# A change to a kernel

A Trainium2 kernel in raw Bass. Each change is traced through the code before it is run; then its result is given, and at the end why.

## The inputs

From the reference program:

~~~python
kernel_name = 'mk_xattn_ffn_d4_seqx_r8_530e8c'
~~~

The reference program's inputs, by name, type and shape:

~~~text
x: float32 [4, 256, 256]
itok_BxS_13_99985: int32 [4, 256]
ctx_2048: float32 [4, 256, 256]
L0_ffn_w1: float32 [682, 256]
L0_ffn_w3: float32 [682, 256]
L0_ffn_w2: float32 [256, 682]
L1_xattn_w: float32 [256]
L1_xattn_u: float32 [256]
L1_ffn_gate_weight: float32 [64, 256]
L1_ffn_inv_mapping: int32 [8, 8]
L1_ffn_mask_up_W: float32 [8, 256, 8]
L1_ffn_gate_W: float32 [8, 176, 256]
L1_ffn_gate_qa: float32 [8, 8, 8, 256]
L1_ffn_gate_qb: float32 [8, 8, 176, 8]
L1_ffn_gate_scale: float32 [8, 176]
L1_ffn_up_W: float32 [8, 176, 256]
L1_ffn_up_qa: float32 [8, 8, 8, 256]
L1_ffn_up_qb: float32 [8, 8, 176, 8]
L1_ffn_up_scale: float32 [8, 176]
L1_ffn_down_W: float32 [8, 256, 176]
L1_ffn_down_qa: float32 [8, 8, 8, 176]
L1_ffn_down_qb: float32 [8, 8, 256, 8]
L1_ffn_down_scale: float32 [8, 256]
L1_ffn_sh_gate_W: float32 [352, 256]
L1_ffn_sh_up_W: float32 [352, 256]
L1_ffn_sh_down_W: float32 [256, 352]
L2_xattn_Wq: float32 [256, 256]
L2_xattn_bq: float32 [256]
L2_xattn_Wkv: float32 [256, 512]
L2_xattn_bkv: float32 [512]
L2_xattn_Wp: float32 [256, 256]
L2_xattn_bp: float32 [256]
L2_ffn_w1: float32 [704, 256]
L2_ffn_w2: float32 [704, 256]
L2_ffn_w3: float32 [256, 704]
L3_xattn_Wq: float32 [256, 256]
L3_xattn_Wg: float32 [256, 256]
L3_xattn_bg: float32 [256]
L3_xattn_Wkv: float32 [512, 256]
L3_xattn_Wo: float32 [256, 256]
L3_ffn_gate_w: float32 [1024, 256]
L3_ffn_up_w: float32 [1024, 256]
L3_ffn_down_w: float32 [256, 1024]
~~~

## The kernel

This version passes the check below. Parts that the changes do not touch are left out, as marked.

~~~python
from contextlib import ExitStack
import math
import concourse.bass as bass
from concourse import mybir
ALU = mybir.AluOpType
ACT = mybir.ActivationFunctionType
AX = mybir.AxisListType
F32 = mybir.dt.float32
BF16 = mybir.dt.bfloat16
I32 = mybir.dt.int32
F32R = mybir.dt.float32r
P = 128
D = 256
# ... lines 14 to 17 left out
TT = TOK // P
# ... lines 19 to 42 left out
def build(nc, a, out, stop=None):
# ... lines 44 to 47 left out
    with ExitStack() as ctx:
# ... lines 49 to 52 left out
        ps = ctx.enter_context(nc.psum_tensor("ps", [P, 8, 512], F32))
# ... lines 54 to 153 left out
                qbT=c([P]), qb_restT=c([PACK]),
                dqaT=c([64]), dqa_restT=c([64]), dT=c([D]), packT=c([D])))
        def part_weights(b):
            b.update(mainT=c([2, 2 * KC * P], F32R), restT=c([2, KC * PACK], F32R), qaT=c([2, KC * P], F32R))
        part_weights(slots[1])
        assert c.at / 256 <= 75.5
        tern_tmp2 = Cut(45.0625)([6 * D])
        c = Cut(0)
        wk = dict(w=c([KC]), u=c([KC]), wb=c([SEQ]), o=c([BATCH, SEQ + 1]), p=c([BATCH, SEQ + 1]),
                  q=c([BATCH, SEQ + 1]), e1=c([BATCH, SEQ]), e2=c([BATCH, SEQ]), ev=c([BATCH, SEQ]),
                  no=c([BATCH, SEQ]), e3=c([BATCH, SEQ]), e4=c([BATCH, SEQ]), num=c([BATCH, SEQ]),
                  den=c([BATCH, SEQ]))
        c = Cut(0)
        masked = Cut(0)([2, 2, TOK], F32R)
        rt = dict(mx=c([TT]), sum=c([TT]), e=c([TT, NE]), sc=c([TT, NE + 2]), top=c([TT, 8]),
                  mr=c([TT, NE + 2]), wd=c([TT, NE]), wdT=c([TOK]), fl=c([TT, NE]), fm=c([TT, NE]),
                  gmx=c([TT * NF]), gt=c([TT, GATES]))
        moe = dict(xe=xc[:, 0], s=xc[:, 1], h=sq[:, 0, :], pack=sq[:, 1, :], wr=act_buf[:, :, :], sr=hid_buf[:, :, :],
                   aw=c([HALF]), xe_parts=c([TH, 2, KC, HALF], F32R))
        part_weights(slots[0])
        assert c.at / 256 <= 45.25
        c = Cut(0)
        q_s = c([HEADS, TOK], BF16)
        k_s = c([HEADS, TOK], BF16)
        v_tok = c([TT, D], BF16)
        q_tok = c([TT, D])
        k_tok = c([TT, D])
        at_q3 = c.at / 256
        q3 = c([TT, HEADS, 3, HD], BF16)
        k3 = c([TT, HEADS, 3, HD], BF16)
        v_t = xc[:, :, :, :].rearrange("p h k t -> p (h k t)").rearrange("p (k t) -> p k t", k=KC)
        vn_t = sq[:, :, :].rearrange("p k t -> p (k t)").bitcast(BF16).rearrange("p (k t) -> p k t", k=KC)
        k_end = c.at / 256
        att_small = dict(amax=c([TT * HEADS]), inv=c([TT * HEADS]), sq=c([TT, HEADS]), sk=c([TT * HEADS]),
                         z=c([TT, HEADS]), rz=c([HEADS]), nm=c([2]), bias=c([2]), sv=c([KC]), vinv=c([KC]),
                         vmax=c([KC]), bvp=c([KC]), bpp=c([KC]), vout=c([KC]))
        bq_row = c([D], parts=1)
        bk_row = c([D], parts=1)
        wkv2 = act_buf[:, :, :]
        wq2 = hid_buf[:, 0, :].rearrange("p (k n) -> p k n", k=KC)
        wp2 = hid_buf[:, 1, :].rearrange("p (k n) -> p k n", k=KC)
        assert c.at / 256 <= late_at
        c2 = Cut(at_q3)
        att_e = xc[:, :, :, :].rearrange("p h k t -> p h (k t)")
        att_p = c2([2, TOK], BF16)
        att_pt = c2([4, TT, P], BF16)
        assert c2.at / 256 <= k_end
        o_tok, o_t = q_tok, k_tok.rearrange("p a b -> p (a b)").rearrange("p (k t) -> p k t", k=KC)
        c = Cut(0)
        wt_l2 = [c([KC, H2], F32R), c([KC, H2], F32R), c([6, D], F32R)]
        lx_nat = [c([KC, D]), c([KC, D]), c([KC, D]), c([4, D])]
        lx_t = [c([KC, D]), c([KC, D]), c([KC, D]), c([KC, 2 * D])]
        c3 = Cut(c.at / 256)
        xn_parts["l2"] = [c3([KC, TOK], F32R) for _ in range(2)]
        hid_parts["l2"] = c3([3, 2, HALF], F32R)
        assert c3.at / 256 <= late_at
        kf = c([TT, D])
        v1 = c([TT, KC, P + 1])
        lx_min = c([2, D])
        lx_exp = c([2, D])
        bd = c([BATCH, KC, P])
        dd = c([BATCH, KC, P])
        bg = c([KC])
        lx_qmin = c([2, KC, SEQ])
        lx_q = c([2, KC, SEQ])
        lx_gate = c([2, KC, SEQ])
        lx_den = c([KC, SEQ])
        lx_o = c([2, KC, SEQ])
        wt_l3 = [c([KC, H3]), c([KC, H3]), c([8, D])]
        assert c.at / 256 <= late_at
        c = Cut(0)
        mxq = c([8 * D])
        mx_s = c([2, 64])
        xn_tok = c([TT, D])
# ... lines 228 to 234 stand in the diff
        const_ready = sem("const_ready")
        load = {n: sem("load_" + n) for n in ("ctx", "x", "tid", "l0", "l1", "mu", "wku", "inv", "moe0", "moe1",
                                               "l2x", "l2", "l3x", "bg", "l3")}
        turned, evac_act, evac_dve = sem("turned"), sem("evac_act"), sem("evac_dve")
        weights_fixed = sem("weights_fixed")
        x_ready = sem("x_ready")
        ln_mean, ln_xc, ln_sq, ln_var, ln_sd, ln_diag, ln_rows, xn_ready = (sem(n) for n in (
            "ln_mean", "ln_xc", "ln_sq", "ln_var", "ln_sd", "ln_diag", "ln_rows", "xn_ready"))
        hid_ready, act_ready, gated, hid_used, y_ready = (sem(n) for n in (
            "hid_ready", "act_ready", "gated", "hid_used", "y_ready"))
        xn_high, xn_low, hid_high, hid_low = (sem(n) for n in ("xn_high", "xn_low", "hid_high", "hid_low"))
        tern_part, tern_sum = sem("tern_part"), sem("tern_sum")
        mx_step = sem("mx_step")
        exp_in, exp_out = sem("exp_in"), sem("exp_out")
        rt_logits, rt_wd, rt_wdt, rt_wdt_sb, rt_flat, rt_gt, rt_gatest, rt_gates_sb = (sem(n) for n in (
            "rt_logits", "rt_wd", "rt_wdt", "rt_wdt_sb", "rt_flat", "rt_gt", "rt_gatest", "rt_gates_sb"))
        moe_masked, moe_fixed, moe_turn_a, moe_turn_d, moe_ev_act, moe_ev_dve, slots_clear = (sem(n) for n in (
            "moe_masked", "moe_fixed", "moe_turn_a", "moe_turn_d", "moe_ev_act", "moe_ev_dve", "slots_clear"))
        moe_xh, moe_xl, moe_high = sem("moe_xh"), sem("moe_xl"), sem("moe_high")
        (moe_mu, moe_wrm, moe_srm, moe_xe, moe_wr, moe_sr, moe_a, moe_aw, moe_h, moe_s, moe_sm, moe_hg, moe_ad,
         moe_awd, moe_y, moe_x) = (sem(n) for n in (
             "moe_mu", "moe_wrm", "moe_srm", "moe_xe", "moe_wr", "moe_sr", "moe_a", "moe_aw", "moe_h", "moe_s",
             "moe_sm", "moe_hg", "moe_ad", "moe_awd", "moe_y", "moe_x"))
        pj_ready, pj_used, v_ready, qk_split, head_turned, head_copied = (sem(n) for n in (
            "pj_ready", "pj_used", "v_ready", "qk_split", "head_turned", "head_copied"))
        vn_ready, vn_turned, v_copied = sem("vn_ready"), sem("vn_turned"), sem("v_copied")
        att_s, att_max, att_bias, att_exp, att_round, att_t, att_copied, att_o, att_o_used = (sem(n) for n in (
            "att_s", "att_max", "att_bias", "att_exp", "att_round", "att_t", "att_copied", "att_o",
            "att_o_used"))
        att_rz = sem("att_rz")
        ot_turned, ot_copied, att_done = sem("ot_turned"), sem("ot_copied"), sem("att_done")
        lx_kv, lx_min_r, lx_exp_r, lx_kf, lx_v, lx_sum, lx_bd = (sem(n) for n in (
            "lx_kv", "lx_min_r", "lx_exp_r", "lx_kf", "lx_v", "lx_sum", "lx_bd"))
        lx_qg, lx_qmin_r, lx_act, lx_qf, lx_att, lx_or, lx_x = (sem(n) for n in (
            "lx_qg", "lx_qmin_r", "lx_act", "lx_qf", "lx_att", "lx_or", "lx_x"))
        xt_turned, xt_copied, xq_ready, xq_turned, xq_copied = (sem(n) for n in (
            "xt_turned", "xt_copied", "xq_ready", "xq_turned", "xq_copied"))
        res_copied = sem("res_copied")
        m_gu, m_act, m_mul, m_h, m_ht, m_htc, m_o, m_res = (sem(n) for n in (
            "m_gu", "m_act", "m_mul", "m_h", "m_ht", "m_htc", "m_o", "m_res"))
        stored = [sem("stored_even"), sem("stored_odd")]
        groups = []
        def turn_in(rows, nat, dst, wait, fixed):
            full = rows // P
            todo = [(r, 2) for r in range(0, full - 1, 2)]
            if full % 2:
                todo.append((full - 1, 1))
            todo = [(r * P, [P] * n) for r, n in todo]
            if rows % P:
                todo.append((full * P, [rows % P]))
            for r0, ws in todo:
                turns = [(P, w, k * 256 + j * P, nat[0:w, r0 // P + j, k * P:(k + 1) * P])
                         for k in range(KC) for j, w in enumerate(ws)]
                n = sum(ws)
                groups.append((turns, [(dst[:, :, r0:r0 + n], P, 0, 256, n)], wait, fixed))
        def turn_out(cols, nat, dst, wait, fixed):
            full = cols // P
            for c0 in range(0, full, 2):
                n = min(2, full - c0)
                turns = [(P, P, j * 256 + r * P, nat[:, r, (c0 + j) * P:(c0 + j + 1) * P])
                         for j in range(n) for r in range(KC)]
                groups.append((turns, [(dst[:, c0:c0 + n, :], P, 0, 256, 256)], wait, fixed))
            if cols % P:
                w = cols % P
                turns = [(w, P, r * P, nat[:, r, full * P:cols]) for r in range(KC)]
                groups.append((turns, [(dst[0:w, full:full + 1, :], w, 0, 256, 256)], wait, fixed))
        marks = {}
        def mark(name, f):
            first = len(groups)
            f()
            marks[name] = (first, len(groups))
        def tokens_turned(nat, dst, wait):
            for h in range(TH):
                for k in range(KC):
# ... lines 309 to 332 left out
        mark("l3", lambda: three(w_l3, wt_l3, H3, None, 3))
# ... lines 334 to 407 left out
        def _(sp):
# ... lines 409 to 431 left out
            def load_slot(f, s):
# ... lines 433 to 450 left out
                down = a["L1_ffn_down_W"][f1].rearrange("f (c p) d -> p (f c) d", p=P)
                go(b["d"][:, :, PACK:], down[:, :, 0:P])
                go(b["d"][:, :, 64:PACK], down[:, :, P:INNER])
# ... lines 454 to 542 left out
        def _(pe):
            def mm(o, l, r, start, stop):
                return pe.matmul(o, l, r, start=start, stop=stop)
            def ln_mean_of(name, h):
# ... lines 547 to 551 left out
                for k in range(KC):
                    last = mm(ps[:, ln_bank(name, h), :], mean_w[:, :], x_t[:, k, tok(h)], k == 0, k == KC - 1)
                last.then_inc(ln_mean, 1)
            def ln_var_of(name, h):
# ... lines 556 to 559 left out
                for j in range(4):
                    for k in range(KC):
                        last = mm(ps[:, ln_bank(name, h) + 1, j:j + 1], sq[:, k, j * P:(j + 1) * P], mean_w[:, 0:1],
                                  k == 0, k == KC - 1)
                last.then_inc(ln_var, 1)
            def ln_rows_of(name, h):
                pe.wait_ge(ln_diag, 2 * LN[name] + h + 1)
                mm(ps[:, ln_bank(name, h) + 1, :], ones[:, :], rsd_diag[:, :, :].rearrange("p a b -> p (a b)"), True,
                   True).then_inc(ln_rows, 1)
            def ffn(s, between=None):
# ... lines 570 to 573 left out
                for h in range(TH):
# ... lines 575 to 581 left out
                    def down(i):
                        u = s["u0"] + h * s["n"] + i
                        if s["split"]:
                            v = s["v0"] + h * s["n"] + i
                            pe.wait_ge(hid_low, v + 1)
                            hid = [hid_parts[name][:, v % 3, j, :] for j in range(2)]
                        else:
                            pe.wait_ge(gated, u + 1)
                            hid = [hid_buf[:, u % 2, :]]
                        if i == 0:
                            pe.wait_ge(x_ready, 2 * L + h + 2)
                        r = s["rows"][i]
                        for o in range(KC):
                            for part in hid:
                                last = mm(ps[:, 4 + o, :], s["w2"](i, o), part[0:r], i == 0 and part is hid[0],
                                          i == s["n"] - 1 and part is hid[-1])
                        last.then_inc(hid_used, 1)
                    for i in range(s["n"]):
# ... lines 600 to 604 left out
                        for j, w in enumerate([s["w1"], s["w3"]] if s["w3"] else [s["w1"]]):
                            for k in range(KC):
                                for x in xs:
                                    last = mm(ps[0:r, b + j, :], w(k, i), x[:, k, tok(h)], k == 0 and x is xs[0],
                                              k == KC - 1 and x is xs[-1])
                        last.then_inc(hid_ready, 1)
                        if i >= lag:
                            down(i - lag)
# ... lines 613 to 620 left out
                    for i in range(s["n"] - lag, s["n"]):
                        down(i)
            def ternary(n):
# ... lines 624 to 626 left out
                mm(ps[:, 7, 0:6], ones[:, :], tern_s[n - 1][:, 0:6], True, True).then_inc(tern_sum, 1)
# ... lines 628 to 682 left out
            for t in range(TT):
                for k in range(KC):
                    last = mm(ps[:, 0, t * NE:(t + 1) * NE], xn_t[:, k, t * P:(t + 1) * P], gw_t[:, k, :],
# ... lines 686 to 697 left out
            for t in range(TT):
                last = mm(ps[:, 3, t * NE:(t + 1) * NE], rt["wdT"][0:NE, t * P:(t + 1) * P], esel[0:NE, :], True, True)
# ... lines 700 to 705 left out
            def correction(f, s, h):
# ... lines 707 to 713 left out
                mm(ps[:, 7, :], rep_r[0:GATES, :], g[0], True, False)
                mm(ps[:, 7, :], rep_r[0:GATES, :], g[1], False, True).then_inc(moe_wrm, 1)
                for o in range(KC):
                    high, low = (mu_parts[0:GATES, j, o * P:(o + 1) * P] for j in range(2))
                    mm(ps[:, o, :], high, g[0], True, False)
                    mm(ps[:, o, :], high, g[1], False, False)
                    last = mm(ps[:, o, :], low, g[0], False, True)
                last.then_inc(moe_mu, 1)
                pe.wait_ge(moe_wr, n + 1)
                mm(ps[:, 7, :], sc_rep_r[0:GATES, :], g[0], True, False)
                mm(ps[:, 7, :], sc_rep_r[0:GATES, :], g[1], False, True).then_inc(moe_srm, 1)
            def in_parts(o, w, h, start, stop):
                m = w.shape[2] // KC
                for k in range(KC):
                    for i, j in ((0, 0), (0, 1), (1, 0)):
                        last = mm(o, w[:, i, k * m:(k + 1) * m], moe["xe_parts"][:, h, j, k, :],
# ... lines 730 to 738 left out
            def inner(f, s, h, last_expert):
# ... lines 740 to 751 left out
                mm(ps[:, 2, :], b["qbT"][0:64, :], aw[0:64, :], False, True).then_inc(moe_h, 1)
                mm(ps[:, 3, :], b["qbT"][64:128, :], aw[64:128, :], False, True).then_inc(moe_h, 1)
                mm(ps[0:PACK, 4, :], b["qb_restT"], aw, False, True).then_inc(moe_h, 1)
            def down_codes(f, s, h):
                n = f * 2 + h
                pe.wait_ge(moe_hg, n * 2 + 2)
                mm(ps[0:64, 2, :], slots[s]["dqaT"], moe["h"], True, False)
                mm(ps[0:64, 2, :], slots[s]["dqa_restT"][64:PACK, :], moe["pack"][64:PACK, :], False, True
                   ).then_inc(moe_ad, 1)
            def result_first(f, s, h):
                n = f * 2 + h
                pe.wait_ge(moe_x, n + 1)
                for o in range(KC):
                    mm(ps[:, 5 + o, :], slots[s]["dT"][:, o * P:(o + 1) * P], moe["h"], True, False)
            def result_second(f, s, h):
                n = f * 2 + h
                pe.wait_ge(moe_awd, n + 1)
                for o in range(KC):
                    last = mm(ps[:, 5 + o, :], slots[s]["packT"][0:PACK, o * P:(o + 1) * P], moe["pack"][0:PACK, :],
# ... lines 771 to 798 left out
            for n in range(2 * TT):
# ... lines 800 to 809 left out
                for k in range(KC):
                    mm(o, src[:, k, t * P:(t + 1) * P], w[:, k, 0:D], k == 0, False)
                mm(o, ones[0:1, :], row, False, True).then_inc(pj_ready, 1)
            for h in range(TH):
                for o in range(KC):
                    n = 2 * h + o
                    bnk = (4, 5, 6, 7)[n]
                    for k in range(KC):
                        last = mm(ps[:, bnk, :], wkv2[:, k, D + o * P:D + (o + 1) * P], ctx_t[:, k, tok(h)],
# ... lines 819 to 841 left out
            def scores(t, i):
                t, i = t + i // HEADS, i % HEADS
                for kh in range(2):
                    last = mm(ps[:, 2 * (i % 2) + kh, :], q_s[0:3 * HD, i, bass.ds(t * P, P)],
# ... lines 846 to 855 left out
            def values(t, j):
# ... lines 857 to 859 left out
                for k in range(TT):
                    last = mm(ps[:, 6, j * HD:(j + 1) * HD], att_pt[:, j % 4, k, :],
# ... lines 862 to 890 left out
            for h in range(TH):
                pe.wait_ge(ot_copied, 2 * h + 2)
                for o in range(KC):
                    for k in range(KC):
                        last = mm(ps[:, 4 + 2 * h + o, :], wp2[:, k, o * P:(o + 1) * P], o_t[:, k, tok(h)],
# ... lines 896 to 908 left out
            for t in range(TT):
                if t == TT // 2:
                    ln_var_of("l3x", 1)
                    ln_rows_of("l3x", 1)
                if t >= 2:
                    pe.wait_ge(lx_kf, t - 1)
                    pe.wait_ge(lx_v, t - 1)
                for j in range(2):
                    for k in range(KC):
                        last = mm(ps[:, 2 * j + t % 2, 0:D], ctx_t[:, k, t * P:(t + 1) * P],
                                  lx_t[3][:, k, j * D:(j + 1) * D], k == 0, k == KC - 1)
                    last.then_inc(lx_kv, 1)
            pe.wait_ge(lx_kf, TT)
            pe.wait_ge(lx_v, TT)
            for b in range(BATCH):
                for m in range(KC):
                    for j in range(2):
                        t = 2 * b + j
                        last = mm(ps[:, b, m * (P + 1):(m + 1) * (P + 1)], kf[:, t, m * P:(m + 1) * P], v1[:, t, m, :],
                                  j == 0, j == 1)
                last.then_inc(lx_sum, 1)
            pe.wait_ge(xn_ready, 2 * LN["l3x"] + 2)
            pe.wait_ge(lx_bd, 1)
            def batch(b):
                return slice(b * SEQ, (b + 1) * SEQ)
            def query_and_gate(b):
                if b:
                    pe.wait_ge(lx_qf, b)
                    pe.wait_ge(lx_act, 2 * b)
                for j in range(2):
                    for o in range(KC):
                        for k in range(KC):
                            last = mm(ps[:, j, o * SEQ:(o + 1) * SEQ], lx_t[j][:, k, o * P:(o + 1) * P],
                                      xn_t[:, k, batch(b)], k == 0, k == KC - 1)
                    last.then_inc(lx_qg, 1)
            query_and_gate(0)
            for b in range(BATCH):
                pe.wait_ge(lx_qf, b + 1)
                for j, w in enumerate((bd, dd)):
                    for m in range(KC):
                        last = mm(ps[:, 2 + j, m * SEQ:(m + 1) * SEQ], w[:, b, m, :], lx_q[:, b % 2, m, :], True, True)
                last.then_inc(lx_att, 1)
                if b + 1 < BATCH:
                    query_and_gate(b + 1)
                pe_turn(pe, "l3", (b, BATCH))
                pe.wait_ge(lx_or, b + 1)
                if b:
                    pe.wait_ge(lx_x, b)
                for o in range(KC):
                    for k in range(KC):
                        last = mm(ps[:, 4, o * SEQ:(o + 1) * SEQ], lx_t[2][:, k, o * P:(o + 1) * P],
                                  lx_o[:, b % 2, k, :], k == 0, k == KC - 1)
                last.then_inc(y_ready, 1)
            evacuated(pe, marks["l3"][1])
            def tokens_turned_back(src, h, done=None):
                for k in range(KC):
                    if done is not None:
                        pe.wait_ge(*done(2 * h + k))
                    for j in range(4):
                        t = 4 * h + j
                        last = pe.transpose(ps[:, 2 * h + k, j * P:(j + 1) * P], src[:, k, t * P:(t + 1) * P],
                                            ident[:, :])
                    last.then_inc(xt_turned, 1)
            for h in range(TH):
                ln_mean_of("l3", h)
            for h in range(TH):
                ln_var_of("l3", h)
                ln_rows_of("l3", h)
                pe.wait_ge(xn_ready, 2 * LN["l3"] + h + 1)
                tokens_turned_back(xn_t, h)
            for h in range(TH):
                tokens_turned_back(x_t, h, lambda n: (xt_copied, n + 1))
            pe.wait_ge(res_copied, 4)
            def tokens_quantised(h):
                pe.wait_ge(xq_ready, h + 1)
                for k in range(KC):
                    for j in range(4):
                        t = 4 * h + j
# ... lines 987 to 998 stand in the diff
                                  wt_l3[j][:, k, c2_ * 512:(c2_ + 1) * 512], k == 0, k == KC - 1)
                    if c2_:
# ... lines 1001 to 1007 stand in the diff
                                        h_tok[:, t % 2, k * P:(k + 1) * P], ident[:, :])
                last.then_inc(m_ht, 1)
            def down(t):
                pe.wait_ge(m_htc, t + 1)
# ... lines 1012 to 1028 stand in the diff
            def ln_sq_of(name, h):
                n = 2 * LN[name] + h
                act.wait_ge(ln_xc, n + 1)
                if n:
                    act.wait_ge(ln_var, n)
                act.activation(sq[:, :, :], xc[:, h], ACT.Square).then_inc(ln_sq, 1)
            def ln_sd_of(name, h):
                n = 2 * LN[name] + h
                act.wait_ge(ln_var, n + 1)
                act.activation(sd[:, h, :], ps[:, ln_bank(name, h) + 1, 0:4], ACT.Sqrt, bias=eps_col[:, :]
                               ).then_inc(ln_sd, 1)
            def ln_high(name, h):
                if name in SPLIT:
                    act.wait_ge(xn_ready, 2 * LN[name] + h + 1)
                    act.activation(xn_parts[name][0][:, :, tok(h)], xn_t[:, :, tok(h)], ACT.Copy).then_inc(xn_high, 1)
            def hidden_high(s, h, i):
                u, v, r = s["u0"] + h * s["n"] + i, s["v0"] + h * s["n"] + i, s["rows"][i]
                act.wait_ge(gated, u + 1)
                if i >= 3 or h:
                    act.wait_ge(hid_used, u - 2)
                act.activation(hid_parts[s["name"]][0:r, v % 3, 0, :], hid_buf[0:r, u % 2, :], ACT.Copy
                               ).then_inc(hid_high, 1)
            def ffn(s, func, scale=None):
                at = ln_steps(s["n"])
                for h in range(TH):
                    norm = INSIDE[s["name"]][h]
                    for i in range(s["n"]):
                        u = s["u0"] + h * s["n"] + i
                        r = s["rows"][i]
                        act.wait_ge(hid_ready, u + 1)
                        if u >= 2:
                            act.wait_ge(gated, u - 1)
                        act.activation(act_buf[0:r, u % 2, :], ps[0:r, 2 * (u % 2), :], func,
                                       scale=1.0 if scale is None else scale[0:r, :]).then_inc(act_ready, 1)
                        if s["split"] and i:
                            hidden_high(s, h, i - 1)
                        if norm and i == at["sq"]:
                            ln_sq_of(*norm)
                        if norm and i == at["sd"]:
                            ln_sd_of(*norm)
                        if norm and i == at["parts"]:
                            ln_high(*norm)
                    if s["split"]:
                        hidden_high(s, h, s["n"] - 1)
            act.wait_ge(const_ready, 1)
            copy_out(act, "x", False)
            ln_sq_of("l0x", 0)
            copy_out(act, "ctx", False)
            ln_sd_of("l0x", 0)
            ffn(l0x, ACT.Silu)
            copy_out(act, "l0", False)
            ffn(l0, ACT.Silu, tern_s[0][:, 8:9])
            ln_sq_of("wkv", 1)
            ln_sd_of("wkv", 1)
            copy_out(act, "l1", False)
            copy_out(act, "small", False)
            for k in range(KC):
                for j, names in enumerate((("e1", "e2"), ("e3", "e4"))):
                    for i, nm in enumerate(names):
                        n = 4 * k + 2 * j + i
                        act.wait_ge(exp_in, n + 1)
                        act.activation(wk[nm], wk[nm], ACT.Exp).then_inc(exp_out, 1)
            for h in range(TH):
                ln_sq_of("l1", h)
                ln_sd_of("l1", h)
            def copy_first(f, s):
                b = slots[s]
                act.wait_ge(moe_turn_a, f * 2 + 1)
                act.activation(b["qaT"][:, 0, :], ps[:, 1, 0:256], ACT.Copy)
                act.activation(b["dqa_restT"][0:PACK], ps[0:PACK, 1, 320:384], ACT.Copy)
                act.activation(b["dqaT"], ps[:, 1, 256:320], ACT.Copy).then_inc(moe_ev_act, 1)
            def copy_second(f, s):
                b = slots[s]
                act.wait_ge(moe_turn_a, f * 2 + 2)
                act.activation(b["restT"][:, 0, :], ps[:, 1, 0:KC * PACK], ACT.Copy)
# ... lines 1104 to 1166 left out
                                   ).then_inc(head_copied, 1)
            def exponentials(t, i):
                act.wait_ge(att_bias, t * HEADS + (i + 1))
                if not (isinstance(t, int) and t * HEADS + i < 2):
                    act.wait_ge(att_round, t * HEADS + (i - 1))
                t, i = t + i // HEADS, i % HEADS
                act.activation(att_e[:, i % 2, :].rearrange("p (a b) -> p a b", a=2),
                               ps[:, 2 * (i % 2):2 * (i % 2) + 2, :], ACT.Exp,
                               bias=att_small["bias"][:, i % 2:i % 2 + 1],
                               scale=att_small["sq"][:, bass.ds(t, 1), i],
                               accum_out=att_small["z"][:, bass.ds(t, 1), i]).then_inc(att_exp, 1)
            def probs_copy(t, j):
                act.wait_ge(att_t, t * HEADS + (j + 1))
                act.activation(att_pt[:, j % 4].rearrange("p a b -> p (a b)"),
                               ps[:, 4 + j % 2, :].bitcast(BF16), ACT.Copy).then_inc(att_copied, 1)
            def query_tile(t, final):
                for i in range(4, HEADS + 2 if final else HEADS + 4):
                    if i < HEADS or not final:
                        exponentials(t, i)
                    probs_copy(t, i - 2)
            exponentials(0, 0)
            exponentials(0, 1)
            exponentials(0, 2)
            probs_copy(0, 0)
            exponentials(0, 3)
            probs_copy(0, 1)
            with act.Fori(0, TT - 1) as t:
                query_tile(t, False)
            query_tile(TT - 1, True)
            ln_sq_of("l2", 0)
            copy_out(act, "l2", False, (0, 2))
            ln_sd_of("l2", 0)
            ln_high("l2", 0)
            copy_out(act, "l2", False, (1, 2))
            ffn(l2, ACT.Sigmoid)
            copy_out(act, "lx", False)
            ln_sq_of("l3x", 1)
            for t in range(TT):
                if t == TT // 2:
                    ln_sd_of("l3x", 1)
                act.wait_ge(lx_kv, 2 * t + 2)
                act.activation(v1[:, t, :, 0:P], ps[:, 2 + t % 2, 0:D].rearrange("p (m n) -> p m n", m=KC), ACT.Copy
                               ).then_inc(lx_v, 1)
                act.wait_ge(lx_min_r, t + 1)
                if t >= 2:
                    act.wait_ge(lx_kf, t - 1)
                act.activation(lx_exp[:, t % 2, :], lx_min[:, t % 2, :], ACT.Exp).then_inc(lx_exp_r, 1)
            act.wait_ge(load["bg"], 16)
            for b in range(BATCH):
                act.wait_ge(lx_qmin_r, b + 1)
                act.activation(lx_qmin[:, b % 2], lx_qmin[:, b % 2], ACT.Exp).then_inc(lx_act, 1)
                act.wait_ge(lx_qg, 2 * b + 2)
                if b >= 2:
                    act.wait_ge(lx_or, b - 1)
                for o in range(KC):
                    last = act.activation(lx_gate[:, b % 2, o, :], ps[:, 1, o * SEQ:(o + 1) * SEQ], ACT.Sigmoid,
                                          bias=bg[:, o:o + 1])
                last.then_inc(lx_act, 1)
                copy_out(act, "l3", False, (b, BATCH))
            for h in range(TH):
                ln_sq_of("l3", h)
                ln_sd_of("l3", h)
            for n in range(4, 8):
                h, k = divmod(n - 4, 2)
                act.wait_ge(xt_turned, n + 1)
                act.activation(x_tok[:, 4 * h:4 * h + 4, k * P:(k + 1) * P],
                               ps[:, n - 4, :].rearrange("p (t d) -> p t d", t=4), ACT.Copy).then_inc(res_copied, 1)
            for n in range(4):
                h, k = divmod(n, 2)
                act.wait_ge(xq_turned, n + 1)
                act.activation(xq_t[:, k, tok(h)], ps[:, 4 + k, :], ACT.Copy).then_inc(xq_copied, 1)
            def gate_act(t):
                act.wait_ge(m_gu, 2 * t + 1)
                if t:
                    act.wait_ge(m_mul, t)
# ... lines 1242 to 1250 stand in the diff
                gate_act(t)
                hidden_copied(t - 1)
            hidden_copied(TT - 1)
        @block.vector
        def _(dve):
            made = 0
            def step(ins):
                nonlocal made
                made += 1
                ins.then_inc(dve_step, 1)
                dve.wait_ge(dve_step, made)
            TS, TTN, STT = dve.tensor_scalar, dve.tensor_tensor, dve.scalar_tensor_tensor
            def b3(v, n):
                return v.unsqueeze(2).to_broadcast([P, v.shape[1], n])
            def ln_xc_of(name, h):
                dve.wait_ge(ln_mean, 2 * LN[name] + h + 1)
                b = ln_bank(name, h)
                TTN(xc[:, h], x_t[:, :, tok(h)], ps[:, b:b + 1, :].to_broadcast([P, KC, HALF]), ALU.subtract
                    ).then_inc(ln_xc, 1)
            def ln_diag_of(name, h):
                n = 2 * LN[name] + h
                dve.wait_ge(ln_sd, n + 1)
                step(dve.reciprocal(rsd[:, h, :], sd[:, h, :]))
                if n:
                    dve.wait_ge(ln_rows, n)
                TTN(rsd_diag[:, :, :], ident[:, :].unsqueeze(1).to_broadcast([P, 4, P]),
                    rsd[:, h, :].unsqueeze(2).to_broadcast([P, 4, P]), ALU.mult).then_inc(ln_diag, 1)
            def ln_xn_of(name, h):
                dve.wait_ge(ln_rows, 2 * LN[name] + h + 1)
                b = ln_bank(name, h) + 1
                TTN(xn_t[:, :, tok(h)], xc[:, h], ps[:, b:b + 1, :].to_broadcast([P, KC, HALF]), ALU.mult
                    ).then_inc(xn_ready, 1)
            def layer_norm(name):
                for h in range(TH):
                    ln_xc_of(name, h)
                for h in range(TH):
                    ln_diag_of(name, h)
                    ln_xn_of(name, h)
            def add_y(h, scalar=None):
                y = ps[:, 4:6, :]
                if scalar is None:
                    return TTN(x_t[:, :, tok(h)], y, x_t[:, :, tok(h)], ALU.add)
                return STT(x_t[:, :, tok(h)], y, scalar, x_t[:, :, tok(h)], ALU.mult, ALU.add)
            def ln_low(name, h):
                if name in SPLIT:
                    dve.wait_ge(xn_high, 2 * SPLIT[name] + h + 1)
                    high, low = xn_parts[name]
                    TTN(low[:, :, tok(h)], xn_t[:, :, tok(h)], high[:, :, tok(h)], ALU.subtract).then_inc(xn_low, 1)
            def hidden_low(s, h, i):
                u, v, r = s["u0"] + h * s["n"] + i, s["v0"] + h * s["n"] + i, s["rows"][i]
                dve.wait_ge(hid_high, v + 1)
                parts = hid_parts[s["name"]]
                TTN(parts[0:r, v % 3, 1, :], hid_buf[0:r, u % 2, :], parts[0:r, v % 3, 0, :], ALU.subtract
                    ).then_inc(hid_low, 1)
            def ffn(s, gate, y_scale=None, between=None):
                at = ln_steps(s["n"])
                for h in range(TH):
                    norm = INSIDE[s["name"]][h]
                    for i in range(s["n"]):
                        u = s["u0"] + h * s["n"] + i
                        r = s["rows"][i]
                        dve.wait_ge(act_ready, u + 1)
                        if s["split"] and (h or i >= 2):
                            dve.wait_ge(hid_low, s["v0"] + h * s["n"] + i - 1)
                        elif u >= 2:
                            dve.wait_ge(hid_used, u - 1)
                        gate(h, i, r, act_buf[0:r, u % 2, :], ps[0:r, 2 * (u % 2), :], ps[0:r, 2 * (u % 2) + 1, :],
                             hid_buf[0:r, u % 2, :]).then_inc(gated, 1)
                        if s["split"] and i:
                            hidden_low(s, h, i - 1)
                        if between:
                            between(h * s["n"] + i)
                        if norm and i == at["xc"]:
                            ln_xc_of(*norm)
                        if norm and i == at["diag"]:
# ... lines 1326 to 1727 left out
                if t >= 2:
                    dve.wait_ge(lx_exp_r, t - 1)
                TS(lx_min[:, t % 2, :], ps[:, t % 2, 0:D], 0.0, None, ALU.min).then_inc(lx_min_r, 1)
                dve.wait_ge(lx_exp_r, t + 1)
                STT(kf[:, t, :], ps[:, t % 2, 0:D], 0.0, lx_exp[:, t % 2, :], ALU.max, ALU.add).then_inc(lx_kf, 1)
            for b in range(BATCH):
                dve.wait_ge(lx_sum, b + 1)
                for m in range(KC):
                    c0 = m * (P + 1)
                    step(TTN(bd[:, b, m, :], ps[:, b, c0:c0 + P], head_mask[:, :], ALU.mult))
                    step(TS(dd[:, b, m, :], head_mask[:, :], ps[:, b, c0 + P:c0 + P + 1], None, ALU.mult))
            dve.sem_inc(lx_bd, 1)
            def query_negative(b):
                dve.wait_ge(lx_qg, 2 * b + 1)
                if b >= 2:
                    dve.wait_ge(lx_qf, b - 1)
                TS(lx_qmin[:, b % 2], ps[:, 0, :].rearrange("p (k t) -> p k t", k=KC), 0.0, None, ALU.min
                   ).then_inc(lx_qmin_r, 1)
            def query_features(b):
                dve.wait_ge(lx_act, 2 * b + 1)
                if b >= 2:
                    dve.wait_ge(lx_att, b - 1)
                STT(lx_q[:, b % 2], ps[:, 0, :].rearrange("p (k t) -> p k t", k=KC), 0.0, lx_qmin[:, b % 2], ALU.max,
                    ALU.add).then_inc(lx_qf, 1)
            query_negative(0)
            query_features(0)
            for b in range(BATCH):
                dve.wait_ge(lx_att, b + 1)
                step(TS(lx_den, ps[:, 3, :].rearrange("p (k t) -> p k t", k=KC), 1e-6, None, ALU.add))
                step(dve.reciprocal(lx_den, lx_den))
                if b + 1 < BATCH:
                    query_negative(b + 1)
                step(TTN(lx_den, ps[:, 2, :].rearrange("p (k t) -> p k t", k=KC), lx_den, ALU.mult))
                dve.wait_ge(lx_act, 2 * b + 2)
                if b >= 2:
                    dve.wait_ge(y_ready, b - 1)
                TTN(lx_o[:, b % 2], lx_den, lx_gate[:, b % 2], ALU.mult).then_inc(lx_or, 1)
                if b + 1 < BATCH:
                    query_features(b + 1)
                dve.wait_ge(y_ready, b + 1)
                xb = x_t[:, :, b * SEQ:(b + 1) * SEQ]
                TTN(xb, ps[:, 4, :].rearrange("p (k t) -> p k t", k=KC), xb, ALU.add).then_inc(lx_x, 1)
                if b % 2:
                    dve.wait_ge(lx_x, b + 1)
                    dve.sem_inc(x_ready, 1)
            for h in range(TH):
                ln_xc_of("l3", h)
            for h in range(TH):
                ln_diag_of("l3", h)
                ln_xn_of("l3", h)
                for k in range(KC):
                    n = 2 * h + k
                    dve.wait_ge(xt_turned, n + 1)
                    dve.tensor_copy(xn_tok[:, 4 * h:4 * h + 4, k * P:(k + 1) * P],
                                    ps[:, n, :].rearrange("p (t d) -> p t d", t=4)).then_inc(xt_copied, 1)
                dve.wait_ge(xt_copied, 2 * h + 2)
                mx_quant(xn_tok[:, 4 * h:4 * h + 4, :].rearrange("p t (a b) -> p (t a) b", b=MX_BLOCK),
                         mxq[:, 0:4 * D], mx_s[:, 0, 0:32], mx_s[:, 1, 0:32], 32, step).then_inc(xq_ready, 1)
                dve.wait_ge(xq_ready, h + 1)
            def product(t):
                h = h_tok[:, t % 2, :]
                dve.wait_ge(m_act, t + 1)
                dve.wait_ge(m_gu, 2 * t + 2)
                if t >= 2:
                    dve.wait_ge(m_ht, t - 1)
                TTN(h.rearrange("p (a b) -> p a b", a=2), ps[:, 2:4, :],
                    h_act.rearrange("p (a b) -> p a b", a=2), ALU.mult).then_inc(m_mul, 1)
                dve.wait_ge(m_mul, t + 1)
                mx_quant(h.rearrange("p (a b) -> p a b", b=MX_BLOCK), mxq[:, 0:H3], mx_s[:, 0, 0:32], mx_s[:, 1, 0:32], 32,
                         step).then_inc(m_h, 1)
            def result(t):
                dve.wait_ge(m_o, t + 1)
                if t >= 2:
                    dve.wait_ge(stored[t % 2], 16 * (t // 2))
                TTN(res[:, t % 2, :], ps[:, 6, 0:D], x_tok[:, t, :], ALU.add).then_inc(m_res, 1)
# ... lines 1803 to 1810 stand in the diff
        'L1_ffn_gate_weight', 'L1_ffn_inv_mapping', 'L1_ffn_mask_up_W', 'L1_ffn_gate_W', 'L1_ffn_gate_qa',
        'L1_ffn_gate_qb', 'L1_ffn_gate_scale', 'L1_ffn_up_W', 'L1_ffn_up_qa', 'L1_ffn_up_qb', 'L1_ffn_up_scale',
        'L1_ffn_down_W', 'L1_ffn_down_qa', 'L1_ffn_down_qb', 'L1_ffn_down_scale', 'L1_ffn_sh_gate_W',
        'L1_ffn_sh_up_W', 'L1_ffn_sh_down_W', 'L2_xattn_Wq', 'L2_xattn_bq', 'L2_xattn_Wkv', 'L2_xattn_bkv',
        'L2_xattn_Wp', 'L2_xattn_bp', 'L2_ffn_w1', 'L2_ffn_w2', 'L2_ffn_w3', 'L3_xattn_Wq', 'L3_xattn_Wg',
        'L3_xattn_bg', 'L3_xattn_Wkv', 'L3_xattn_Wo', 'L3_ffn_gate_w', 'L3_ffn_up_w', 'L3_ffn_down_w']
def kernel(**inputs):
    import numpy as _np
    import concourse.bacc as _bacc
    from concourse import mybir as _mybir
    from concourse.bass_utils import run_bass_kernel_spmd as _run
    nc = _bacc.Bacc("TRN2", target_bir_lowering=False, num_devices=1)
    arrays, args = {}, {}
    for name in _INS:
        v = _np.ascontiguousarray(inputs[name])
        arrays[f"in_{name}"] = v
        args[name] = nc.dram_tensor(f"in_{name}", v.shape, _mybir.dt.from_np(v.dtype), kind="ExternalInput").ap()
    out = nc.dram_tensor("out_0", (BATCH, SEQ, D), F32, kind="ExternalOutput").ap()
    build(nc, args, out)
    r = _run(nc, [arrays], core_ids=[0])
    return r.results[0]["out_0"]
~~~

## The check

Each version is built for the chip and then run in the instruction-level simulator with its race detector on. The run must end, and the outputs must be finite and agree with the reference within bounds. A version can fail by a data race, a semaphore race, a deadlock, NaN or inf, wrong values, a read of memory that it has not written, or a refusal by the build. The simulator fills memory that was never written with NaN and refuses most reads of bytes that still belong to an earlier tile. The race detector takes semaphore waits and drains, with what follows from them, as order. Queue order serves between TensorE's matmuls and transposes, except in the row-tile case below; on another engine it does not order a compute instruction's write after an earlier compute instruction's read, whatever the distance. It also counts as data races, when nothing orders them, two engines on one PSUM bank and 32-partition quadrant, reads included; two matmuls from different row tiles of one tiling mode into one bank and quadrant; and two Pool instructions in which different Q7 cores both read or both write the same 16 partitions, the cores being counted from each operand's start partition. A wait on an engine's compute instruction covers its earlier compute instructions. Most reads of SBUF or PSUM bytes last written under another tensor's name are refused, padding included.

## Change 1, to the kernel above

~~~diff
--- before.py
+++ after.py
@@ -228,7 +228,7 @@
         xq_t = c([KC, TOK])
         h_tok = c([2, H3])
         h_act = c([H3])
-        hq_t = c([8, P])
+        hq_t = c([2, 8, P])
         x_tok = c([TT, D])
         res = c([2, D])
         dve_step, act_step, pool_step = sem("dve_step"), sem("act_step"), sem("pool_step")
@@ -987,12 +987,11 @@
                         last = pe.transpose(ps[:, 4 + k, j * P:(j + 1) * P], xn_tok[:, t, k * P:(k + 1) * P],
                                             ident[:, :])
                     last.then_inc(xq_turned, 1)
-            def gate_up(t, steps):
-                if steps[0] == 0:
-                    if t:
-                        pe.wait_ge(m_mul, t)
-                    pe.wait_ge(xq_copied, 2 * (t // 4) + 2)
-                for i in steps:
+            def gate_up(t):
+                if t:
+                    pe.wait_ge(m_mul, t)
+                pe.wait_ge(xq_copied, 2 * (t // 4) + 2)
+                for i in range(4):
                     j, c2_ = divmod(i, 2)
                     for k in range(KC):
                         last = mm(ps[:, i, :], xq_t[:, k, t * P:(t + 1) * P],
@@ -1001,7 +1000,9 @@
                         last.then_inc(m_gu, 1)
             def hidden_turned(t):
                 pe.wait_ge(m_h, t + 1)
-                if t == 0:
+                if t:
+                    pe.wait_ge(m_htc, t)
+                else:
                     pe.wait_ge(xq_copied, 4)
                 for k in range(8):
                     last = pe.transpose(ps[:, 4 + k // 4, (k % 4) * P:(k % 4 + 1) * P],
@@ -1012,17 +1013,18 @@
                 if t:
                     pe.wait_ge(m_res, t)
                 for k in range(8):
-                    last = mm(ps[:, 6, 0:D], hq_t[:, k, :], wt_l3[2][:, k, :], k == 0, k == 7)
+                    last = mm(ps[:, 6, 0:D], hq_t[:, t % 2, k, :], wt_l3[2][:, k, :], k == 0, k == 7)
                 last.then_inc(m_o, 1)
             tokens_quantised(0)
-            gate_up(0, range(4))
+            gate_up(0)
             tokens_quantised(1)
-            for t in range(1, TT):
-                gate_up(t, range(3))
-                hidden_turned(t - 1)
-                gate_up(t, (3,))
-                down(t - 1)
-            hidden_turned(TT - 1)
+            gate_up(1)
+            for t in range(TT):
+                hidden_turned(t)
+                if t:
+                    down(t - 1)
+                if t + 2 < TT:
+                    gate_up(t + 2)
             down(TT - 1)
         @block.scalar
         def _(act):
@@ -1242,9 +1244,9 @@
                 act.activation(h_act.rearrange("p (a b) -> p a b", a=2), ps[:, 0:2, :], ACT.Silu).then_inc(m_act, 1)
             def hidden_copied(t):
                 act.wait_ge(m_ht, t + 1)
-                if t:
-                    act.wait_ge(m_o, t)
-                act.activation(hq_t.rearrange("p a b -> p (a b)").rearrange("p (a b) -> p a b", a=2), ps[:, 4:6, :],
+                if t >= 2:
+                    act.wait_ge(m_o, t - 1)
+                act.activation(hq_t[:, t % 2].rearrange("p a b -> p (a b)").rearrange("p (a b) -> p a b", a=2), ps[:, 4:6, :],
                                ACT.Copy).then_inc(m_htc, 1)
             gate_act(0)
             for t in range(1, TT):
@@ -1803,8 +1805,8 @@
             product(0)
             product(1)
             for t in range(TT - 2):
+                product(t + 2)
                 result(t)
-                product(t + 2)
             result(TT - 2)
             result(TT - 1)
 _INS = ['x', 'itok_BxS_13_99985', 'ctx_2048', 'L0_ffn_w1', 'L0_ffn_w3', 'L0_ffn_w2', 'L1_xattn_w', 'L1_xattn_u',
~~~

### Trace

1. The diff, hunk by hunk.
 - `hq_t` grows from `[8, P]` to `[2, 8, P]`; `x_tok` and `res` move up by 4 KiB.
 - `gate_up(t)` loses `steps` and runs all four banks 0 to 3, with the `m_mul` wait for t>0 and the `xq_copied` wait every time.
 - `hidden_turned(t)` gains `wait_ge(m_htc, t)` for t>0 (banks 4, 5).
 - `down(t)` reads `hq_t[:, t % 2, k, :]`, and the PE driver is reordered: `gate_up` runs ahead, and `down(t - 1)` follows `hidden_turned(t)`.
 - `hidden_copied(t)` writes `hq_t[:, t % 2]` and waits `m_o >= t - 1` for t>=2 instead of `m_o >= t`.
 - The DVE loop runs `product(t + 2)` before `result(t)`.

2. Space and overlay. In words, with D=256, TT=8, TOK=1024, KC=2, H3=1024: mxq 2048, mx_s 128, xn_tok 2048, xq_t 2048, h_tok 2048, h_act 1024. So `hq_t` starts at 9344 and now ends at 11392, `x_tok` ends at 13440, `res` at 13952 (54.5 KiB). Does that reach `wt_l3`, which is live here? The earlier cut places before `wt_l3`: two `[KC,H2]` (4·H2), 1536, lx_nat 2560, lx_t 2560, kf 2048, v1 2064, lx_min and lx_exp 1024, bd and dd 2048, bg 2, qmin/q/gate 3072, den 512, o 1024. Without H2 that is 18450 words, over 72 KiB. The new end is well below, and `assert c.at / 256 <= late_at` of that cut bounds a larger range.

3. What did the moved bytes hold before? 9344 to 13952 lies over lx_t, kf, v1 or lx_min, depending on H2. `x_tok` is written by Act only after `xt_turned >= 5`. PE reaches those transposes after all lx matmuls, and after `xn_ready` of l3, which DVE gives after its last lx work. The last readers of the lx buffers are thus ordered before. `res` and `hq_t` are written later still. Each half of `hq_t` takes 1024 words from `ps[:, 4:6, :]`, so it is whole before `down` reads it. `x_tok` is complete because PE waits `res_copied` 4 first.

4. Operands. `hq_t[:, t % 2]` is `[P, 8, P]`; flattening and splitting with a=2 gives `[P, 2, 512]`, matching `ps[:, 4:6, :]`. The stationary `hq_t[:, t % 2, k, :]` is `[128, 128]` F32 in SBUF. Both are legal.

5. PE order by hand. tokens_quantised(0), gate_up(0), tokens_quantised(1), gate_up(1); t=0: turned(0), gate_up(2); t=1: turned(1), down(0), gate_up(3); t=5: turned(5), down(4), gate_up(7); t=6: turned(6), down(5); t=7: turned(7), down(6); then down(7). All eight gate_ups and downs occur, in ascending order.

6. Banks 0 to 3. Could `gate_up(2)` overwrite what product(1) still reads? It waits `m_mul >= 2`, incremented by the product TTN of t=1, which reads banks 2 and 3. That TTN itself waited `m_act >= 2`, so Act's read of banks 0 and 1 is over too. At t=7 the wait is m_mul 7: product(6). In the other direction, gate_act(t) waits m_gu 2t+1, given after i=1, while PE goes on only in banks 2 and 3; the product waits 2t+2. Closed by `pe.wait_ge(m_mul, t)`.

7. Banks 4 and 5. tokens_quantised(1) prints no wait on the copies of h=0, but `gate_up(0)` ahead of it waits `xq_copied >= 2`; that call keeps its place and wait. turned(0) waits `xq_copied` 4. turned(1) waits `m_htc >= 1`, so hidden_copied(0) has finished reading. The old ordering through an earlier `down` is gone, and the new `pe.wait_ge(m_htc, t)` stands in for it; at t=7 it asks for 7 copies, 0 to 6.

8. The two `hq_t` halves. hidden_copied(2) writes half 0, which down(0) reads: it waits `m_o >= 1`, i.e. down(0) complete. hidden_copied(7) waits 6: downs 0 to 5, and down(5) is the last reader of half 1. hidden_copied(1) needs no wait, since half 1 has no earlier reader under that name. down(t) waits `m_htc >= t + 1`. Write after write on Act runs through the same m_o, since down(t-2) waited for the earlier copy.

9. Bank 6. down(1) waits `m_res >= 1`, so result(0) has read; result(t) waits m_o t+1. Does down(t+1) ever start between? No, its m_res wait holds it.

10. Deadlock. DVE: product(0), product(1), product(2), result(0), product(3), result(1), ..., product(7), result(5), result(6), result(7).
 - product(2) needs m_ht 1 and m_gu 6: turned(0) and gate_up(2). gate_up(2) needs m_mul 2, given by product(1). No result is needed.
 - result(0) needs m_o 1: down(0), behind turned(1), which needs m_h 2 (product(1)) and m_htc 1.
 - m_htc 1 comes from hidden_copied(0), behind gate_act(1) on Act, which needs gate_up(1) and m_mul 1. Both are available.
 - Middle trip, t=3: turned(3) needs m_h 4 (product(3)) and m_htc 3; hidden_copied(2) sits behind gate_act(3), fed by gate_up(3) issued at t=1. product(3) sits behind result(0), whose down(0) was issued at t=1. down(2) needs m_res 2: result(1) follows product(3) and needs down(1), issued at t=2. gate_up(5) needs m_mul 5: product(4) follows result(1) and needs m_ht 3 and gate_up(4), both issued at t=2.
 - Last: result(5) needs down(5) at t=6, behind turned(6), which needs product(6). product(7) needs m_ht 6 and gate_up(7), both issued by t=5. hidden_copied(7) needs m_o 6, available before turned(7) completes its chain. No cycle.

11. DVE and `h_tok`. product(2) rewrites half 0 after `m_ht >= 1`; product(7) waits 6, which is turned(5). The scratch `mxq` is reused by consecutive products, but each quantisation starts after `dve.wait_ge(m_mul, t + 1)`. A wait on that TTN covers the earlier DVE instructions, the last one of the previous `mx_quant` included. `result` touches only bank 6, `x_tok` and `res`, and keeps its `stored` wait; the store lines on SP are left out and unchanged.

12. Semaphores. m_gu, m_ht, m_o come only from PE; m_htc and m_act only from Act; m_mul, m_h, m_res only from DVE. Each is raised in ascending t. `h_act` stays single: gate_act(t) waits m_mul t, so product(t-1) has read it.

13. Weighing. No access was left without an order, no cycle found, and the overlay stays clear of `wt_l3`. The riskiest new access is turned(t) writing banks 4 and 5 before down(t-1), closed by `pe.wait_ge(m_htc, t)`; next is the second `hq_t` half, closed by `act.wait_ge(m_o, t - 1)`. The forecast is a pass.

Verdict before the run: it passes the check (chance of passing: 93 in 100).

### Result

The version passed the check.

## Why change 1 passed

A near version failed with a data race:

~~~text
PsumBankConflict: PSUM bank conflict (core 0): PE WRITE(ps) and the earlier Activation READ(ps) both use PSUM bank 4, partitions 0-31, and nothing orders them: the earlier instruction is Activation instruction #624 and engine PE is only synchronized with Activation instructions through #623.
Prior Instruction I-4888 : ACT Activation wait:S[m_ht]>=1 out=[dt.float32@arena_set+9344:[[40192, 128], [1, 1024]]] in=[dt.float32@ps_set+2048:[[4096, 128], [1, 1024]], 0, 1, 0] func=ActivationFunctionType.Copy  update:S[m_htc]++1
[cut]
~~~

From that version to this one:

~~~diff
--- before.py
+++ after.py
@@ -1001,5 +1001,7 @@
             def hidden_turned(t):
                 pe.wait_ge(m_h, t + 1)
-                if t == 0:
+                if t:
+                    pe.wait_ge(m_htc, t)
+                else:
                     pe.wait_ge(xq_copied, 4)
                 for k in range(8):
~~~

The place that could most easily break is PSUM banks 4 and 5. `hidden_turned(t)` rewrites both, and `hidden_copied(t - 1)` reads them through `ps[:, 4:6, :]`. Before the change `down(t - 1)` ran between two turns on PE, and `down(t)` begins with `pe.wait_ge(m_htc, t + 1)`, so that wait also protected the banks. The new loop issues `hidden_turned(t)` ahead of `down(t - 1)`, so `pe.wait_ge(m_htc, t)` must order the read before the write.

The near version lacks only that wait. Its message names the Act copy waiting `m_ht` >= 1 and writing from 9344, the start of `hq_t`: `hidden_copied(0)`, #624. The PE instruction is cut; likely it is a transpose of `hidden_turned(1)`. PE reached only #623, likely `gate_act(1)`, through `m_h` >= 2 and product(1)'s wait on `m_act`; Act issues the copy after it.

The deciding rule is the check's, which counts two engines on one PSUM bank and 32-partition quadrant as a race unless ordered, reads included. The PSUM page of the Trainium skill says the chip does not arbitrate such a collision but raises an error and spoils colliding reads. The near version on a chip: not run.

The trace in hindsight. The forecast was right. Step 7 decided it: it names the lost ordering through `down` and the wait that replaces it, and the near version's message fits that. Recounted: `hq_t` starts at 2048 + 128 + 2048 + 2048 + 2048 + 1024 = 9344, the address in the message; `res` ends at 13952; the words before `wt_l3`, without H2, come to 18450; at t=7 `m_htc` is 7 and `m_o` is 6. Steps 2 and 3 rest partly on the unprinted H2: the bound of step 2 holds without it, while the four buffers that step 3 names cannot be confirmed, though its ordering covers every lx buffer. Step 11 leaves the SP stores unseen; the pass settles that doubt, and those on slots and deadlock, for the simulator only.

To carry over. When a software pipeline is reordered so that a PSUM producer runs ahead of a consumer matmul, check whether that matmul's wait also kept the producer off banks another engine was still copying out, and find the wait that replaces it.
